# Ordering of GpSimd work against the joint normalisation root in the cross-attention phase

A Trainium2 kernel in raw Bass, reviewed for correctness before it was run.

## The reference

~~~python
import numpy as np
import jax
import jax.numpy as jnp
def _softmax(x, axis=-1):
    return jax.nn.softmax(x, axis=axis)
def _gelu(x):
    return jax.nn.gelu(x, approximate=True)
def _silu(x):
    return jax.nn.silu(x)
def _sigmoid(x):
    return jax.nn.sigmoid(x)
def _layernorm(x, axis=-1, eps=1e-05):
    m = jnp.mean(x, axis=axis, keepdims=True)
    v = jnp.var(x, axis=axis, keepdims=True)
    return (x - m) / jnp.sqrt(v + eps)
def _scatter_add(tgt, idx, src, axis=0):
    return tgt.at[idx].add(src)
def _segment_sum(src, seg, n):
    return jax.ops.segment_sum(src, seg, n)
kernel_name = 'mk_decoder_postln_d1_seqx_r4_3601ca'
def setup_inputs(seed: int=0):
    np.random.seed(seed)
    _w = jnp.asarray
    def _rec_inputs():
        import jax
        import jax.numpy as jnp
        _rk = jax.random.key(seed)
        x = -0.0003929 + 0.9999 * jax.random.normal(jax.random.fold_in(_rk, 1), (16, 256, 256), jnp.float32)
        _lenS = 256 - jax.random.randint(jax.random.fold_in(_rk, 7), (16,), 0, max(1, 256 // 4) + 1, jnp.int32)
        _lenS2 = 120 - jax.random.randint(jax.random.fold_in(_rk, 8), (16,), 0, max(1, 120 // 4) + 1, jnp.int32)
        _ctx_768P = jax.random.normal(jax.random.fold_in(_rk, 11), (16, 16, 192), jnp.float32)
        _ctx_768c = jax.random.dirichlet(jax.random.fold_in(_rk, 511), 0.3 * jnp.ones((16,), jnp.float32), (16, 120))
        _ctx_768t = jnp.einsum('bsk,bkd->bsd', _ctx_768c, _ctx_768P)
        _ctx_768t = _ctx_768t * jax.lax.rsqrt(jnp.mean(jnp.square(_ctx_768t)) + 1e-12) * 0.953939
        ctx_768 = -0.00055796 + 0.999787 * (_ctx_768t + 0.3 * jax.random.normal(jax.random.fold_in(_rk, 611), (16, 120, 192), jnp.float32))
        return (x, ctx_768)
    x, ctx_768 = _rec_inputs()
    def _L0_attn_setup():
        import math
        import jax, jax.numpy as jnp
        import numpy as np
        L, D, H, F = (4, 256, 16, 1024)
        HD = D // H
        EPS = 1e-05
        def get_alibi_slopes(num_heads):
            closest = 2 ** math.floor(math.log2(num_heads))
            base = 2 ** (-2 ** (-(math.log2(closest) - 3)))
            slopes = base ** np.arange(1, closest + 1)
            if closest != num_heads:
                extra_base = 2 ** (-2 ** (-(math.log2(2 * closest) - 3)))
                extra = extra_base ** np.arange(1, 2 * (num_heads - closest) + 1, 2)
                slopes = np.concatenate([slopes, extra])
            return jnp.asarray(slopes, dtype=jnp.float32)
        def build_mask(num_heads, T):
            pos = jnp.arange(T)
            dist = pos[None, :] - pos[:, None]
            alibi = get_alibi_slopes(num_heads)[:, None, None] * dist[None]
            causal = jnp.where(dist > 0, -jnp.inf, 0.0).astype(jnp.float32)
            return causal[None] + alibi
        def layer_norm(x, w, b):
            mu = jnp.mean(x, axis=-1, keepdims=True)
            var = jnp.mean(jnp.square(x - mu), axis=-1, keepdims=True)
            return (x - mu) * jax.lax.rsqrt(var + EPS) * w + b
        def mha(x, mask, Wi, bi, Wo, bo):
            B, T, _ = x.shape
            qkv = x @ Wi.T + bi
            q, k, v = jnp.split(qkv, 3, axis=-1)
            q = q.reshape(B, T, H, HD).transpose(0, 2, 1, 3)
            k = k.reshape(B, T, H, HD).transpose(0, 2, 1, 3)
            v = v.reshape(B, T, H, HD).transpose(0, 2, 1, 3)
            scores = jnp.einsum('bhqd,bhkd->bhqk', q, k) / math.sqrt(HD)
            scores = scores + mask[None]
            attn = jax.nn.softmax(scores, axis=-1)
            out = jnp.einsum('bhqk,bhkd->bhqd', attn, v)
            out = out.transpose(0, 2, 1, 3).reshape(B, T, D)
            return out @ Wo.T + bo
        key = jax.random.key(seed)
        ks = jax.random.split(key, 13)
        s = 0.02
        inp = {'x': jax.random.normal(ks[0], (2, 512, D), dtype=jnp.float32), 'in_proj_w': jax.random.normal(ks[1], (L, 3 * D, D), dtype=jnp.float32) * s, 'in_proj_b': jnp.zeros((L, 3 * D), dtype=jnp.float32), 'out_proj_w': jax.random.normal(ks[2], (L, D, D), dtype=jnp.float32) * s, 'out_proj_b': jnp.zeros((L, D), dtype=jnp.float32), 'ffn1_w': jax.random.normal(ks[3], (L, F, D), dtype=jnp.float32) * s, 'ffn1_b': jnp.zeros((L, F), dtype=jnp.float32), 'ffn2_w': jax.random.normal(ks[4], (L, D, F), dtype=jnp.float32) * s, 'ffn2_b': jnp.zeros((L, D), dtype=jnp.float32), 'ln1_w': jnp.ones((L, D), dtype=jnp.float32), 'ln1_b': jnp.zeros((L, D), dtype=jnp.float32), 'ln2_w': jnp.ones((L, D), dtype=jnp.float32), 'ln2_b': jnp.zeros((L, D), dtype=jnp.float32), 'final_w': jnp.ones((D,), dtype=jnp.float32), 'final_b': jnp.zeros((D,), dtype=jnp.float32)}
        return inp
    _L0_attn_all = _L0_attn_setup()
    _L0_attn_in = {k: v for k, v in _L0_attn_all.items() if k in ('in_proj_w', 'in_proj_b', 'out_proj_w', 'out_proj_b', 'ffn1_w', 'ffn1_b', 'ffn2_w', 'ffn2_b', 'ln1_w', 'ln1_b', 'ln2_w', 'ln2_b', 'final_w', 'final_b')}
    del _L0_attn_all
    def _L0_xattn_setup():
        import jax, jax.numpy as jnp
        import numpy as np
        IMAGE_DIM = 256
        TEXT_DIM = 192
        NUM_HEADS = 16
        HEAD_DIM = IMAGE_DIM // NUM_HEADS
        key = jax.random.key(seed)
        ks = jax.random.split(key, 14)
        B, N, M = (4, 1024, 128)
        s_img = 1.0 / np.sqrt(IMAGE_DIM)
        s_txt = 1.0 / np.sqrt(TEXT_DIM)
        s_ff = 1.0 / np.sqrt(2 * IMAGE_DIM)
        return {'x': jax.random.normal(ks[0], (B, N, IMAGE_DIM), jnp.float32), 'y': jax.random.normal(ks[1], (B, M, TEXT_DIM), jnp.float32), 'Wq': jax.random.normal(ks[2], (IMAGE_DIM, IMAGE_DIM), jnp.float32) * s_img, 'bq': jax.random.normal(ks[3], (IMAGE_DIM,), jnp.float32) * s_img, 'Wk': jax.random.normal(ks[4], (TEXT_DIM, IMAGE_DIM), jnp.float32) * s_txt, 'bk': jax.random.normal(ks[5], (IMAGE_DIM,), jnp.float32) * s_txt, 'Wv': jax.random.normal(ks[6], (TEXT_DIM, IMAGE_DIM), jnp.float32) * s_txt, 'bv': jax.random.normal(ks[7], (IMAGE_DIM,), jnp.float32) * s_txt, 'W1': jax.random.normal(ks[8], (IMAGE_DIM, 2 * IMAGE_DIM), jnp.float32) * s_img, 'b1': jax.random.normal(ks[9], (2 * IMAGE_DIM,), jnp.float32) * s_img, 'W2': jax.random.normal(ks[10], (2 * IMAGE_DIM, IMAGE_DIM), jnp.float32) * s_ff, 'b2': jax.random.normal(ks[11], (IMAGE_DIM,), jnp.float32) * s_ff}
    _L0_xattn_all = _L0_xattn_setup()
    _L0_xattn_in = {k: v for k, v in _L0_xattn_all.items() if k in ('Wq', 'bq', 'Wk', 'bk', 'Wv', 'bv', 'W1', 'b1', 'W2', 'b2')}
    del _L0_xattn_all
    def _L0_ffn_setup():
        import jax, jax.numpy as jnp
        import numpy as np
        from jax import lax
        D = 256
        H = 1024
        E = 8
        TOPK = 2
        key = jax.random.key(seed)
        ks = jax.random.split(key, 7)
        s = 0.02
        return {'x': jax.random.normal(ks[0], (2, 512, D), dtype=jnp.float32), 'W1': jax.random.normal(ks[1], (E, D, H), dtype=jnp.float32) * s, 'b1': jnp.zeros((E, H), dtype=jnp.float32), 'W2': jax.random.normal(ks[2], (E, H, D), dtype=jnp.float32) * s, 'b2': jnp.zeros((E, D), dtype=jnp.float32), 'Wr': jax.random.normal(ks[3], (D, E), dtype=jnp.float32) * s, 'br': jnp.zeros((E,), dtype=jnp.float32)}
    _L0_ffn_all = _L0_ffn_setup()
    _L0_ffn_in = {k: v for k, v in _L0_ffn_all.items() if k in ('W1', 'b1', 'W2', 'b2', 'Wr', 'br')}
    del _L0_ffn_all
    return {'x': x, 'ctx_768': ctx_768, 'L0_attn_in_proj_w': _L0_attn_in['in_proj_w'], 'L0_attn_in_proj_b': _L0_attn_in['in_proj_b'], 'L0_attn_out_proj_w': _L0_attn_in['out_proj_w'], 'L0_attn_out_proj_b': _L0_attn_in['out_proj_b'], 'L0_attn_ffn1_w': _L0_attn_in['ffn1_w'], 'L0_attn_ffn1_b': _L0_attn_in['ffn1_b'], 'L0_attn_ffn2_w': _L0_attn_in['ffn2_w'], 'L0_attn_ffn2_b': _L0_attn_in['ffn2_b'], 'L0_attn_ln1_w': _L0_attn_in['ln1_w'], 'L0_attn_ln1_b': _L0_attn_in['ln1_b'], 'L0_attn_ln2_w': _L0_attn_in['ln2_w'], 'L0_attn_ln2_b': _L0_attn_in['ln2_b'], 'L0_attn_final_w': _L0_attn_in['final_w'], 'L0_attn_final_b': _L0_attn_in['final_b'], 'L0_xattn_Wq': _L0_xattn_in['Wq'], 'L0_xattn_bq': _L0_xattn_in['bq'], 'L0_xattn_Wk': _L0_xattn_in['Wk'], 'L0_xattn_bk': _L0_xattn_in['bk'], 'L0_xattn_Wv': _L0_xattn_in['Wv'], 'L0_xattn_bv': _L0_xattn_in['bv'], 'L0_xattn_W1': _L0_xattn_in['W1'], 'L0_xattn_b1': _L0_xattn_in['b1'], 'L0_xattn_W2': _L0_xattn_in['W2'], 'L0_xattn_b2': _L0_xattn_in['b2'], 'L0_ffn_W1': _L0_ffn_in['W1'], 'L0_ffn_b1': _L0_ffn_in['b1'], 'L0_ffn_W2': _L0_ffn_in['W2'], 'L0_ffn_b2': _L0_ffn_in['b2'], 'L0_ffn_Wr': _L0_ffn_in['Wr'], 'L0_ffn_br': _L0_ffn_in['br']}
def reference(x, ctx_768, L0_attn_in_proj_w, L0_attn_in_proj_b, L0_attn_out_proj_w, L0_attn_out_proj_b, L0_attn_ffn1_w, L0_attn_ffn1_b, L0_attn_ffn2_w, L0_attn_ffn2_b, L0_attn_ln1_w, L0_attn_ln1_b, L0_attn_ln2_w, L0_attn_ln2_b, L0_attn_final_w, L0_attn_final_b, L0_xattn_Wq, L0_xattn_bq, L0_xattn_Wk, L0_xattn_bk, L0_xattn_Wv, L0_xattn_bv, L0_xattn_W1, L0_xattn_b1, L0_xattn_W2, L0_xattn_b2, L0_ffn_W1, L0_ffn_b1, L0_ffn_W2, L0_ffn_b2, L0_ffn_Wr, L0_ffn_br):
    import jax
    import jax.numpy as jnp
    def _L0_attn_ref(x, in_proj_w, in_proj_b, out_proj_w, out_proj_b, ffn1_w, ffn1_b, ffn2_w, ffn2_b, ln1_w, ln1_b, ln2_w, ln2_b, final_w, final_b):
        import math
        import jax, jax.numpy as jnp
        import numpy as np
        L, D, H, F = (4, 256, 16, 1024)
        HD = D // H
        EPS = 1e-05
        def get_alibi_slopes(num_heads):
            closest = 2 ** math.floor(math.log2(num_heads))
            base = 2 ** (-2 ** (-(math.log2(closest) - 3)))
            slopes = base ** np.arange(1, closest + 1)
            if closest != num_heads:
                extra_base = 2 ** (-2 ** (-(math.log2(2 * closest) - 3)))
                extra = extra_base ** np.arange(1, 2 * (num_heads - closest) + 1, 2)
                slopes = np.concatenate([slopes, extra])
            return jnp.asarray(slopes, dtype=jnp.float32)
        def build_mask(num_heads, T):
            pos = jnp.arange(T)
            dist = pos[None, :] - pos[:, None]
            alibi = get_alibi_slopes(num_heads)[:, None, None] * dist[None]
            causal = jnp.where(dist > 0, -jnp.inf, 0.0).astype(jnp.float32)
            return causal[None] + alibi
        def layer_norm(x, w, b):
            mu = jnp.mean(x, axis=-1, keepdims=True)
            var = jnp.mean(jnp.square(x - mu), axis=-1, keepdims=True)
            return (x - mu) * jax.lax.rsqrt(var + EPS) * w + b
        def mha(x, mask, Wi, bi, Wo, bo):
            B, T, _ = x.shape
            qkv = x @ Wi.T + bi
            q, k, v = jnp.split(qkv, 3, axis=-1)
            q = q.reshape(B, T, H, HD).transpose(0, 2, 1, 3)
            k = k.reshape(B, T, H, HD).transpose(0, 2, 1, 3)
            v = v.reshape(B, T, H, HD).transpose(0, 2, 1, 3)
            scores = jnp.einsum('bhqd,bhkd->bhqk', q, k) / math.sqrt(HD)
            scores = scores + mask[None]
            attn = jax.nn.softmax(scores, axis=-1)
            out = jnp.einsum('bhqk,bhkd->bhqd', attn, v)
            out = out.transpose(0, 2, 1, 3).reshape(B, T, D)
            return out @ Wo.T + bo
        T = x.shape[1]
        mask = build_mask(H, T)
        for i in range(L):
            xn = layer_norm(x, ln1_w[i], ln1_b[i])
            x = x + mha(xn, mask, in_proj_w[i], in_proj_b[i], out_proj_w[i], out_proj_b[i])
            xn = layer_norm(x, ln2_w[i], ln2_b[i])
            h = jax.nn.gelu(xn @ ffn1_w[i].T + ffn1_b[i], approximate=False)
            x = x + (h @ ffn2_w[i].T + ffn2_b[i])
        return layer_norm(x, final_w, final_b)
    def _L0_xattn_ref(x, y, Wq, bq, Wk, bk, Wv, bv, W1, b1, W2, b2):
        import jax, jax.numpy as jnp
        import numpy as np
        IMAGE_DIM = 256
        TEXT_DIM = 192
        NUM_HEADS = 16
        HEAD_DIM = IMAGE_DIM // NUM_HEADS
        B, N, _ = x.shape
        M = y.shape[1]
        q = (x @ Wq + bq).reshape(B, N, NUM_HEADS, HEAD_DIM)
        k = (y @ Wk + bk).reshape(B, M, NUM_HEADS, HEAD_DIM)
        v = (y @ Wv + bv).reshape(B, M, NUM_HEADS, HEAD_DIM)
        scale = 1.0 / np.sqrt(HEAD_DIM)
        scores = jnp.einsum('bnhd,bmhd->bhnm', q, k) * scale
        attn = jax.nn.softmax(scores, axis=-1)
        out = jnp.einsum('bhnm,bmhd->bnhd', attn, v).reshape(B, N, IMAGE_DIM)
        h = jax.nn.relu(out @ W1 + b1)
        return h @ W2 + b2
    def _L0_ffn_ref(x, W1, b1, W2, b2, Wr, br):
        import jax, jax.numpy as jnp
        import numpy as np
        from jax import lax
        D = 256
        H = 1024
        E = 8
        TOPK = 2
        B, S, _ = x.shape
        xf = x.reshape(-1, D)
        logits = xf @ Wr + br
        topv, _ = lax.top_k(logits, TOPK)
        thresh = topv[:, TOPK - 1:TOPK]
        masked = jnp.where(logits >= thresh, logits, -jnp.inf)
        weights = jax.nn.softmax(masked, axis=-1)
        h = jax.nn.gelu(jnp.einsum('td,edh->eth', xf, W1) + b1[:, None, :], approximate=False)
        expert_out = jnp.einsum('eth,ehd->etd', h, W2) + b2[:, None, :]
        out = jnp.einsum('etd,te->td', expert_out, weights)
        return out.reshape(B, S, D)
    x = _layernorm(x + _L0_attn_ref(x, L0_attn_in_proj_w, L0_attn_in_proj_b, L0_attn_out_proj_w, L0_attn_out_proj_b, L0_attn_ffn1_w, L0_attn_ffn1_b, L0_attn_ffn2_w, L0_attn_ffn2_b, L0_attn_ln1_w, L0_attn_ln1_b, L0_attn_ln2_w, L0_attn_ln2_b, L0_attn_final_w, L0_attn_final_b), axis=-1)
    x = _layernorm(x + _L0_xattn_ref(x, ctx_768, L0_xattn_Wq, L0_xattn_bq, L0_xattn_Wk, L0_xattn_bk, L0_xattn_Wv, L0_xattn_bv, L0_xattn_W1, L0_xattn_b1, L0_xattn_W2, L0_xattn_b2), axis=-1)
    x = _layernorm(x + _L0_ffn_ref(x, L0_ffn_W1, L0_ffn_b1, L0_ffn_W2, L0_ffn_b2, L0_ffn_Wr, L0_ffn_br), axis=-1)
    return x
_drawn_inputs = setup_inputs
def setup_inputs(seed=0):
    import zlib
    import numpy as np
    out = dict(_drawn_inputs(seed))
    spreads = {'L0_attn_in_proj_b': (0.0, 0.1),
     'L0_attn_out_proj_b': (0.0, 0.1),
     'L0_attn_ffn1_b': (0.0, 0.1),
     'L0_attn_ffn2_b': (0.0, 0.1),
     'L0_attn_ln1_w': (1.0, 0.6),
     'L0_attn_ln1_b': (0.0, 0.603),
     'L0_attn_ln2_w': (1.0, 0.6),
     'L0_attn_ln2_b': (0.0, 0.519),
     'L0_attn_final_w': (1.0, 0.2),
     'L0_attn_final_b': (0.0, 0.1),
     'L0_ffn_b1': (0.0, 0.318),
     'L0_ffn_b2': (0.0, 0.1),
     'L0_ffn_br': (0.0, 0.1)}
    factors = {'L0_xattn_bq': 4.662, 'L0_xattn_bk': 8.0}
    for name, (base, spread) in spreads.items():
        noise = np.random.default_rng([zlib.crc32(name.encode()), seed]).standard_normal(out[name].shape)
        drawn = base * np.exp(spread * noise) if base else spread * noise
        out[name] = jnp.asarray(drawn.astype(out[name].dtype))
    for name, factor in factors.items():
        out[name] = (out[name] * factor).astype(out[name].dtype)
    return out
~~~

## The kernel before

This version passed the check below.

Parts that the change does not touch are left out, as marked.

~~~python
from contextlib import ExitStack
import concourse.bass as bass
from concourse import mybir
ALU = mybir.AluOpType
ACT = mybir.ActivationFunctionType
AX = mybir.AxisListType
F32 = mybir.dt.float32
F16 = mybir.dt.float16
BF16 = mybir.dt.bfloat16
P = 128
D = 256
KD = D // P
B, T = 16, 256
N_TOK = B * T
GT = 512
NG = N_TOK // GT
TT = GT // P
GB = GT // T
L = 4
H, HD = 16, 16
F = 1024
KF = F // P
C = 4
S, E_CTX = 120, 192
F2 = 512
KF2 = F2 // P
E = 8
EPS = 1e-5
WS = 64.0
R_MAX = 63
# ... lines 31 to 56 left out
NEWTON = 3
NORM_STEPS = 2 * TT + 3 + 3 * NEWTON
# ... lines 59 to 117 left out
class CrossStart:
    LAG = 5
    NORMS = 3
    SPLITS = ((0, 3 * KD * D), (3 * KD * D, 3 * KD * D + KD * F2), (3 * KD * D + KD * F2, 3 * KD * D + 2 * KD * F2 + KD * E))
    def __init__(self, sb, sem, shared, dram):
# ... lines 123 to 147 left out
        self.stats_in = [sig(f"stats{i}", TT) for i in range(self.NORMS)]
        self.rooted = sig("rooted", n + 3 + 3 * NEWTON)
        self.zf, self.mix, self.z1 = sig("zf", TT), sig("mix", 3), sig("z1", TT)
    def load_constants(self, sp):
# ... lines 152 to 181 left out
    def joint_root(self, dve, n):
        stats, mean_var, var, square, slope, half, root, rooted = (
            self.stats, self.mean_var, self.var, self.square, self.slope, self.half, self.root, self.rooted)
        for i, g in enumerate((n, n - 1, n - self.LAG)):
            if 0 <= g < NG:
                dve.wait_ge(self.stats_in[i].sem, self.stats_in[i].after(g))
                part_from_wait(dve, self.shared["dve_gate"])
        for t in range(self.NORMS * TT):
            dve.bn_aggr(mean_var[:, t, :], stats[:, t, :]).then_inc(rooted.sem, 1)
        k = self.NORMS * TT
        dve.wait_ge(rooted.sem, rooted.after(n, k))
        dve.tensor_scalar(var[:, :], mean_var[:, :, 1], EPS, None, ALU.add).then_inc(rooted.sem, 1)
        dve.wait_ge(rooted.sem, rooted.after(n, k + 1))
        dve.tensor_scalar(half[:, :], var[:, :].bitcast(mybir.dt.int32), 1, None, ALU.logical_shift_right)\
           .then_inc(rooted.sem, 1)
        dve.wait_ge(rooted.sem, rooted.after(n, k + 2))
        dve.tensor_scalar(root[0][:, :].bitcast(mybir.dt.int32), half[:, :], -1.0, float(0x5F3759DF),
                          ALU.mult, ALU.add).then_inc(rooted.sem, 1)
        for i in range(NEWTON):
            k += 3
            y, new = root[i % 2], root[(i + 1) % 2]
            dve.wait_ge(rooted.sem, rooted.after(n, k))
            dve.tensor_tensor(square[:, :], y[:, :], y[:, :], ALU.mult).then_inc(rooted.sem, 1)
            dve.wait_ge(rooted.sem, rooted.after(n, k + 1))
            dve.scalar_tensor_tensor(slope[:, :], square[:, :], -0.5, var[:, :], ALU.mult, ALU.mult)\
               .then_inc(rooted.sem, 1)
            dve.wait_ge(rooted.sem, rooted.after(n, k + 2))
            dve.scalar_tensor_tensor(new[:, :], slope[:, :], 1.5, y[:, :], ALU.add, ALU.mult)\
               .then_inc(rooted.sem, 1)
    def scale_tiles(self, dve, i, n, src, out, done):
        rstd = self.root[NEWTON % 2]
        dve.wait_ge(self.rooted.sem, self.rooted.after(n))
        for t in range(TT):
            at = i * TT + t
# ... lines 216 to 240 left out
def decoder(nc, sb, sem, psum, shared, dram):
    x, ident, ident16, QS, KS, VS = (shared[k] for k in ("x", "ident", "ident16", "QS", "KS", "VS"))
    W, M, SC, O = psum["W"], psum["M"], psum["S"], psum["O"]
    start = shared["start"]
    END_OF = L * NG - 1
    CH = 512
    PARTS = {"qkv": range(0, 3), "o": range(3, 4), "f1": range(4, 8), "f2": range(8, 12)}
    NCH = 12
    assert KD * (3 * D + D + F) + KF * D == CH * NCH and KD * 3 * D == 3 * CH and KD * F == 4 * CH
    NRAW = 4
# ... lines 251 to 261 left out
    AHEAD_COLS = 8
    qbias = sb("qbias", [P, 2], F32)
    COL = {"qkb": 0, "ln1w": 4, "ln1b": 6, "ln2w": 8, "ln2b": 10, "f1b": 12}
    HALF = P // 2
# ... lines 266 to 269 left out
    QK = shared["QK"]
# ... lines 271 to 287 left out
    ST = 3
# ... lines 289 to 303 left out
    R = len(W)
    READERS = {
# ... lines 306 to 309 left out
    ROUND = {"T1": 1, "QK": 1, "MT0": 1, "MT1": 1, "V": 0, "MT2": 0, "MT3": 0, "OS": -1, "OT": -1, "OP": -1,
# ... lines 311 to 321 left out
    PRE, HEAD, SECOND = tiles_of(True, False, False, False), tiles_of(True, True, False, False), \
        tiles_of(True, True, True, False)
    STEADY, LAST = tiles_of(True, True, True, True), tiles_of(False, True, True, True)
    TAIL, END = tiles_of(False, False, True, True), tiles_of(False, False, False, True)
    BEFORE = {id(PRE): [], id(HEAD): [PRE], id(SECOND): [HEAD], id(STEADY): [SECOND, STEADY],
# ... lines 327 to 914 left out
    def _(dve):
        for s in (w_lo, qb_ready, ln1_steps, z1, xl1, mx_in, rd_in, on_in, ol, xo, ln2_steps, z2, xl2, y_x, h_l[1],
                  *start.stats_in, start.rooted, start.zf, start.z1):
            dve.sem_inc(s.sem, s.credit())
        dve.wait_ge(value_cols_in, 16)
# ... lines 920 to 1172 left out
def cross(nc, sb, sem, psum, shared, dram):
    x, ident, ident16, QS, KS, VS = (shared[k] for k in ("x", "ident", "ident16", "QS", "KS", "VS"))
    W, M, SC, O = psum["W"], psum["M"], psum["S"], psum["O"]
# ... lines 1176 to 1205 left out
    CH = GB
    CS = 4 * S
# ... lines 1208 to 1218 left out
    A = first_weight_blocks(shared)
    A_ORDER = (2, 1, 4, 7, 5, 6, 3)
# ... lines 1221 to 1225 left out
    R = len(W)
    READERS = {"T1": [(xh1, 1), (xl1, 1)], "V": [(v_f, GB)], "QK": [(qk_f, 1), (qk_h, 1)], "MT": [(mrow_in, 1)],
# ... lines 1228 to 1231 left out
    BODIES = range(-4, NG + 3)
    ORDER = (
# ... lines 1234 to 1238 left out
    TILES = [(stage, n + off, k) for n in BODIES for stage, off, k in ORDER if has(n + off)]
    AT = {tile: i for i, tile in enumerate(TILES)}
# ... lines 1241 to 1693 left out
    def _(dve):
# ... lines 1695 to 1710 left out
                              M.rearrange("p (r x) -> p r x", r=2)[:, :, 0:CS].rearrange("p r (i q k) -> p r i q k", i=2, q=2),
                              AX.X, ALU.max, negate=True).then_inc(mx_in.sem, 1)
        def outputs(n, t):
            dve.wait_ge(OS_ps.sem, OS_ps.after(n, t + 1))
            if t == 0:
                dve.wait_ge(OT_ps.sem, OT_ps.after(n - 1))
            bank = work("OS", n, t)[:, :].rearrange("p (h d) -> p h d", h=H)
            dve.reciprocal(rden[:, t, :], bank[:, :, HD]).then_inc(rd_in.sem, 1)
            dve.wait_ge(rd_in.sem, rd_in.after(n, t + 1))
            dve.tensor_tensor(On[:, t, :].rearrange("p (h d) -> p h d", h=H), bank[:, :, 0:HD],
                              rden[:, t, :].unsqueeze(2).to_broadcast([P, H, HD]), ALU.mult)\
               .then_inc(on_in.sem, 1)
        def outputs_low(n, k):
            dve.wait_ge(oh.sem, oh.after(n, k + 1))
            dve.scalar_tensor_tensor(oT[1][:, k, :], work("OT", n, k)[:, :], value_col[k], oT[0][:, k, :],
                                     ALU.add, ALU.subtract).then_inc(ol.sem, 1)
        def residual(n, k):
            if k == 0:
                dve.wait_ge(z1b.sem, z1b.after(n))
            dve.wait_ge(Y_ps.sem, Y_ps.after(n, k + 1))
            part = x[:, bass.ds(n * TT + 2 * k, 2), :].rearrange("p t d -> p (t d)")
            dve.scalar_tensor_tensor(part, work("Y", n, k)[:, :], 1.0 / WS, part, ALU.mult, ALU.add)\
               .then_inc(y_in.sem, 1)
        def last_stats(n):
            dve.wait_ge(y_in.sem, y_in.after(n))
            start.tile_stats(dve, 2, start.x_tiles(n))
        def last_scaled(n):
            start.scale_tiles(dve, 2, n + start.LAG, start.x_tiles(n), start.x_tiles(n), z2)
        def last_low(n, k):
            dve.wait_ge(xf2.sem, xf2.after(n, k + 1))
            dve.tensor_tensor(xT[1][1][:, k, :], work("T2", n, k)[:, :], xT[1][0][:, k, :], ALU.subtract)\
               .then_inc(xl2.sem, 1)
        def router_chosen(n):
            dve.wait_ge(R_ps.sem, R_ps.after(n))
            dve.scalar_tensor_tensor(logit[:, :, :], work("R", n, 0)[:, 0:TT * E].rearrange("p (t e) -> p t e", t=TT),
                                     1.0 / WS, router_bias.unsqueeze(1).to_broadcast([P, TT, E]),
                                     ALU.mult, ALU.add).then_inc(route.sem, 1)
            dve.wait_ge(route.sem, route.after(n, 1))
            part_from_wait(dve, shared["dve_gate"])
            for t in range(TT):
                dve.max(top[:, t, :], logit[:, t, :]).then_inc(route.sem, 1)
            dve.wait_ge(route.sem, route.after(n, TT + 1))
            dve.tensor_tensor(less[:, :, :], logit[:, :, :], top[:, :, 0:1].to_broadcast([P, TT, E]), ALU.subtract)\
               .then_inc(route.sem, 1)
            dve.tensor_tensor(chosen[:, :, :], logit[:, :, :], top[:, :, 1:2].to_broadcast([P, TT, E]), ALU.is_ge)\
               .then_inc(route.sem, 1)
        def router_weights(n):
            dve.wait_ge(route.sem, route.after(n, TT + 3))
            dve.wait_ge(powers.sem, powers.after(n))
            dve.tensor_tensor(power[:, :, :], power[:, :, :], chosen[:, :, :], ALU.mult).then_inc(route.sem, 1)
            dve.wait_ge(route.sem, route.after(n, TT + 4))
            dve.tensor_reduce(total[:, :], power[:, :, :], AX.X, ALU.add).then_inc(route.sem, 1)
            dve.wait_ge(route.sem, route.after(n, TT + 5))
            dve.reciprocal(total[:, :], total[:, :]).then_inc(route.sem, 1)
            dve.wait_ge(route.sem, route.after(n, TT + 6))
            dve.tensor_tensor(power[:, :, :], power[:, :, :], total[:, :].unsqueeze(2).to_broadcast([P, TT, E]),
                              ALU.mult).then_inc(route.sem, 1)
            dve.wait_ge(route.sem, route.after(n, TT + 7))
            for scale, dst in ((1.0, weight), (1.0 / WS, weight_ws)):
                for t in range(TT):
                    dve.tensor_scalar(dst[:, :].rearrange("p (e n) -> p n e", e=E)[:, bass.ds(n * TT + t, 1), :],
                                      power[:, t:t + 1, :], scale, None, ALU.mult)
        def first_weights_low(p):
            i = A_ORDER.index(p)
            dve.wait_ge(s_e_hi, i + 1)
            dve.scalar_tensor_tensor(expert_half(shared, 1)[:, p - 1, :], A[p], WS, expert_half(shared, 0)[:, p - 1, :],
                                     ALU.mult, ALU.subtract).then_inc(s_e_lo, 1)
        def first_weights_sum(p):
            dve.wait_ge(s_e_raw[0], 16)
            i = (7, 5, 6, 3).index(p)
            if i > 0:
                dve.wait_ge(s_e_sum, i)
            if p in (6, 3):
                dve.wait_ge(s_e_lo, {6: 2, 3: 1}[p])
            first_weight_sum(dve, A, p).then_inc(s_e_sum, 1)
        for n in BODIES:
            if has(n):
                maxima(n, 0, 1)
            if n == NG + 2:
                first_weights_sum(6)
            if has(n - 3):
                last_low(n - 3, 0)
            if has(n + 2) and n + 2 > 1:
                start.first_scaled(dve, n + 2)
            if has(n - 3):
                last_low(n - 3, 1)
            if n == NG + 2:
                first_weights_sum(3)
                first_weights_low(5)
            if n == NG + 1:
                for p in A_ORDER[0:3]:
                    first_weights_low(p)
            if has(n - 2):
                residual(n - 2, 0)
            if n == NG + 1:
                first_weights_sum(7)
                first_weights_sum(5)
            if has(n + 3) and n + 3 > 2:
                start.first_stats(dve, n + 3)
            if has(n):
                maxima(n, 1, 0)
            if has(n - 2):
                residual(n - 2, 1)
            if has(n - 1):
                outputs(n - 1, 0)
            if has(n):
                maxima(n, 1, 1)
            if has(n + 1):
                sum_low(n + 1, 0)
            if has(n - 3):
                router_chosen(n - 3)
            if has(n - 1):
                outputs(n - 1, 1)
            if has(n):
                maxima(n, 2, 0)
            if has(n - 1):
                outputs(n - 1, 2)
                outputs(n - 1, 3)
            if has(n):
                maxima(n, 2, 1)
            if has(n + 1):
                sum_low(n + 1, 1)
            if has(n - 1):
                outputs_low(n - 1, 0)
                outputs_low(n - 1, 1)
            if has(n):
                maxima(n, 3, 0)
            if has(n - 2):
                last_stats(n - 2)
            if has(n + 2) and n + 2 > 0:
                start.sum_stats(dve, n + 2)
            if has(n):
                maxima(n, 3, 1)
            if 1 < n + 3 < NG + start.LAG:
                start.joint_root(dve, n + 3)
            if has(n - 2):
                last_scaled(n - 2)
            if has(n + 2) and n + 2 > 0:
                sum_scaled(n + 2)
            if has(n + 1):
                maxima(n + 1, 0, 0)
            if n == 0:
                start.outputs_low(dve)
            if has(n - 3):
                router_weights(n - 3)
    @block.gpsimd
    def _(pool):
        for s in (ctx_l, qk_l, h_l, z1b):
            pool.sem_inc(s.sem, s.credit())
        pool.wait_ge(s_const, 16 * 3)
        def add_bias(n):
            pool.wait_ge(z1.sem, z1.after(n))
            pool.tensor_tensor(x[:, bass.ds(n * TT, TT), :], z[1][:, :, :], row["b2"].unsqueeze(1)
                               .to_broadcast([P, TT, D]), ALU.add).then_inc(z1b.sem, 1)
        def context_low(n):
            pool.wait_ge(ctx_h.sem, ctx_h.after(n))
            pool.tensor_tensor(ctx[n % 2][1][:, :, :], ctx32[:, :, :], ctx[n % 2][0][:, :, :], ALU.subtract)\
                .then_inc(ctx_l.sem, 1)
        def hidden_low(n, m):
            pool.wait_ge(h_h.sem, h_h.after(n, m + 1))
            pool.wait_ge(h_f.sem, h_f.after(n, m + 1))
            if m == 0:
                pool.wait_ge(Y_ps.sem, Y_ps.after(n - 1))
            pool.tensor_tensor(hT[1][:, m, :], h32[:, m, :], hT[0][:, m, :], ALU.subtract).then_inc(h_l.sem, 1)
        def first_pair_sum(p):
            if p == 5:
                pool.wait_ge(O_ps.sem, O_ps.after(NG - 1))
                pool.wait_ge(shared["first_x"], 16)
            wait(pool, x_sum, 0, X_SUM[p] - 1)
            if p == 6:
                wait(pool, x_lo[1], 0, 1)
            if p == 4:
                wait(pool, x_lo[0], 0, 2)
            pair_sum(pool, B, p).then_inc(x_sum.sem, 1)
        def first_pair_low(p):
            wait(pool, x_hi, 0, X_AT[p])
            pool.tensor_tensor(xB[1][:, p - 1, :], B[p], xB[0][:, p - 1, :], ALU.subtract)\
                .then_inc(x_lo[0 if p in X_LOW[0] else 1].sem, 1)
        def query_key_low(n, m):
            pool.wait_ge(qk_h.sem, qk_h.after(n, m + 1))
            pool.wait_ge(qk_f.sem, qk_f.after(n, m + 1))
            if m % 2 == 0:
                pool.wait_ge(heads_in[m // 2].sem, heads_in[m // 2].after(n - 1))
            width = GT if m % 2 == 0 else GB * S
            pool.tensor_tensor(QK[1][:, m, 0:width], qk32[:, m % 2, 0:width], QK[0][:, m, 0:width],
                               ALU.subtract).then_inc(qk_l.sem, 1)
        for n in BODIES:
            if has(n) and n > 1:
                start.add_first(pool, n, 0)
            if has(n) and n > 1:
                start.add_first(pool, n, 1)
                start.add_first(pool, n, 2)
            if n == NG + 2:
                first_pair_sum(5)
                first_pair_sum(7)
            if has(n - 3):
                hidden_low(n - 3, 0)
            if has(n - 1):
                query_key_low(n - 1, 0)
                query_key_low(n - 1, 1)
                add_bias(n - 1)
            if has(n - 3):
                hidden_low(n - 3, 1)
                hidden_low(n - 3, 2)
                hidden_low(n - 3, 3)
            if n == NG + 2:
                for p in (3, 1, 2):
                    first_pair_low(p)
                first_pair_sum(6)
                first_pair_sum(4)
                for p in (5, 7, 6, 4):
                    first_pair_low(p)
            if has(n - 1):
                query_key_low(n - 1, 2)
                query_key_low(n - 1, 3)
            if has(n):
                context_low(n)
    block_ctx.close()
def expert_raw(shared, i):
    return shared["PR"][i].rearrange("p s n -> p (s n)")[:, 0:KD * F]
QUARTER = F // 2
assert QUARTER == GT
def blocks_of(at):
    return {(k, c): at[:, k, c * QUARTER:(c + 1) * QUARTER] for k in range(KD) for c in range(2)}
PRODUCTS = 7
def first_weight_blocks(shared):
    own = blocks_of(expert_raw(shared, 0).rearrange("p (k n) -> p k n", k=KD))
    s3 = shared["PR"][0].rearrange("p s n -> p (s n)")[:, KD * F:KD * F + QUARTER]
    return {1: own[0, 0], 2: own[1, 0], 4: own[1, 1], 5: own[0, 1], 6: own[0, 0], 3: own[1, 0], 7: s3}
def first_weight_sum(engine, A, p):
    out, a, b, op = {7: (A[7], A[1], A[5], ALU.subtract), 5: (A[5], A[5], A[4], ALU.add),
                     6: (A[6], A[5], A[1], ALU.subtract), 3: (A[3], A[2], A[6], ALU.subtract)}[p]
    return engine.tensor_tensor(out, a, b, op)
X_ORDER = (1, 2, 5, 3, 7, 6, 4)
X_AT = {p: i + 1 for i, p in enumerate(X_ORDER)}
X_SUM = {5: 1, 7: 2, 6: 3, 4: 4}
X_LOW = ((1, 2, 5), (3, 7, 6, 4))
def pair_blocks(shared):
    own = blocks_of(shared["stage"])
    t1 = shared["PR"][0].rearrange("p s n -> p (s n)")[:, KD * F + QUARTER:KD * F + 2 * QUARTER]
    return {1: own[0, 0], 2: own[1, 0], 3: own[1, 1], 5: t1, 7: own[0, 1], 6: own[1, 1], 4: own[1, 0]}
def pair_sum(engine, B, p):
    out, a, b = {5: (B[5], B[7], B[1]), 7: (B[7], B[3], B[7]), 6: (B[6], B[3], B[5]), 4: (B[4], B[2], B[6])}[p]
    return engine.tensor_tensor(out, a, b, ALU.subtract)
def first_pair_half(shared, h):
    at = shared["spare"][:, :].bitcast(F16)[:, h * PRODUCTS * GT:(h + 1) * PRODUCTS * GT]
    return at.rearrange("p (i n) -> p i n", i=PRODUCTS)
def expert_half(shared, h):
    at = (shared["QS"], shared["KS"])[h].rearrange("p j n -> p (j n)")[:, 0:PRODUCTS * QUARTER]
    return at.rearrange("p (i n) -> p i n", i=PRODUCTS)
def experts(nc, sb, sem, banks, shared, dram, out):
    x, weight, weight_ws = shared["x"], shared["expert_weight"], shared["expert_weight_ws"]
    HB, YB = banks[0:4], banks[4:8]
    NP, NI = NG // 2, KF // 2
    ROUNDS = E * NP * NI
    PT = 2 * TT
    w1 = [[expert_half(shared, h) for h in range(2)], [sb(f"e_w1_{h}", [P, PRODUCTS, QUARTER], F16) for h in range(2)]]
    w2_even = shared["VS16"].rearrange("p (h k n) -> p h k n", h=2, k=KF)
    w2 = [[w2_even[:, h] for h in range(2)], [sb(f"e_w2_{h}", [P, KF, D], F16) for h in range(2)]]
    w2_raw = expert_raw(shared, 1).rearrange("p (k n) -> p k n", k=KF)
    A = first_weight_blocks(shared)
    stage = shared["stage"]
    B = pair_blocks(shared)
    own_x = [sb(f"e_xB{h}", [P, NP - 1, PRODUCTS, GT], F16) for h in range(2)]
    xB = [[first_pair_half(shared, h), *(own_x[h][:, p] for p in range(NP - 1))] for h in range(2)]
    b1 = sb("e_b1", [P, E, KF], F32)
    b2 = [sb(f"e_b2_{i}", [P, 1, D], F32) for i in range(2)]
    PLACE = ((0, 0), (1, 1), (0, 1), (1, 0))
    h32 = [sb(f"e_h32_{i}", [P, 4, GT], F32) for i in range(2)]
    common = sb("e_common", [P, GT], F32)
    scaled = sb("e_scaled", [P, D], F32)
    hT = [[sb(f"e_hT{i}_{h}", [P, 2, 2 * GT], F16) for h in range(2)] for i in range(2)]
    z = stage.rearrange("p k (a d) -> p (k a) d", d=D)
    stats, mean_var = sb("e_stats", [P, PT, 6], F32), sb("e_mean_var", [P, PT, 2], F32)
    var, square, slope = (sb(f"e_{name}", [P, PT], F32) for name in ("var", "square", "slope"))
    half_bits = sb("e_half_bits", [P, PT], mybir.dt.int32)
    root = [sb(f"e_root{i}", [P, PT], F32) for i in range(2)]
    shift = sb("e_shift", [P, PT], F32)
    def count(name, per, unit=1, of=None):
        return Count(None if of else sem("e_" + name), per, unit, shared["spent"][of] if of else None)
    s_b1, b2_in = sem("e_b1_in"), [count(f"b2_in{i}", 1, 16) for i in range(2)]
    raw_in = [count(f"raw_in{i}", 1, 16) for i in range(2)]
    w_sum, w1_hi, w1_lo = count("w_sum", 4), count("w1_hi", PRODUCTS), count("w1_lo", PRODUCTS)
    w2_hi, w2_lo, first_lo = count("w2_hi", 4), count("w2_lo", 4), count("first_lo", 7)
    stage_in, x_sum, x_hi = count("stage_in", 1, 16), count("x_sum", 4), count("x_hi", PRODUCTS)
    x_lo = [count(f"x_lo{i}", len(X_LOW[i])) for i in range(2)]
    P_ps, snap, added = count("P_ps", PRODUCTS, of="H_ps"), count("snap", 1), count("added", 7)
    h_f, h_h, h_l = (count(name, 4, of=name) for name in ("h_f", "h_h", "h_l"))
    Y_ps, y_x = count("Y_ps", PT // 2, of="Y_ps"), count("y_x", PT, of="y_x")
    bias_x, bias_last = count("bias_x", PT, of="xo"), count("bias_last", 2 * PT, of="xf2")
    NORM = 2 * PT + 3 + 3 * NEWTON + 1
    steps, z_in, z_out = count("steps", NORM), [count(None, TT, of=f"z{i + 1}") for i in range(2)], count("z_out", 2, 16)
    P_ORDER = (1, 2, 6, 7, 5, 3, 4)
    P_AT = {p: i + 1 for i, p in enumerate(P_ORDER)}
    SUM_OF = {2: 1, 6: 2, 7: 3, 5: 5, 3: 6, 4: 7}
    BLOCK_SUM = (1, 5, 6, 7)
    def bank_of(r, p):
        return HB[(r * PRODUCTS + P_AT[p] - 1) % len(HB)]
    T_ORDER = tuple(range(TT, PT)) + tuple(range(TT))
    A_ORDER = (2, 1, 4, 5, 6, 3, 7)
    A_AT = {p: i + 1 for i, p in enumerate(A_ORDER)}
    A_SUM = {7: 1, 5: 2, 6: 3, 3: 4}
    def place(r):
        return r // (NP * NI), r // NI % NP, r % NI
    def y_bank(tile):
        return YB[tile // 2][:, tile % 2 * D:(tile % 2 + 1) * D]
    block_ctx = ExitStack()
    block = block_ctx.enter_context(nc.Block())
    @block.sync
    def _(sp):
        sp.dma_start(b1[:, :, :], dram["expert_b1"]).then_inc(s_b1, 16)
        def load_bias(e):
            wait(sp, bias_x, (e - 2) * NP + NP - 1)
            sp.dma_start(b2[e % 2][:, 0, :], dram["expert_b2"][e * D:(e + 1) * D].partition_broadcast(P))\
              .then_inc(b2_in[e % 2].sem, 16)
        def load_first(e):
            if e == 1:
                wait(sp, first_lo, 0, 3)
            else:
                wait(sp, w1_lo, e - 2)
            sp.dma_start(expert_raw(shared, 0), dram["expert_weights"][e, :, 0:KD * F]).then_inc(raw_in[0].sem, 16)
        def load_second(e):
            if e == 1:
                wait(sp, first_lo, 0)
            else:
                wait(sp, w2_lo, e - 2)
            sp.dma_start(expert_raw(shared, 1), dram["expert_weights"][e, :, KD * F:]).then_inc(raw_in[1].sem, 16)
        def load_pair(p):
            for s in x_lo:
                wait(sp, s, p - 2)
            sp.dma_start(stage[:, :, :], dram["xT_f32"][:, :, p * 2 * GT:(p + 1) * 2 * GT]).then_inc(stage_in.sem, 16)
        load_pair(1)
        load_bias(0)
        load_bias(1)
        load_first(1)
        load_second(1)
        load_pair(2)
        load_pair(3)
        for e in range(2, E):
            load_first(e)
            load_second(e)
            load_bias(e)
        rows = out.rearrange("b t d -> (b t) d")
        for p in range(NP):
            for g in (1, 0):
                wait(sp, z_in[1 - g], p)
                at = (2 * p + g) * GT
                sp.dma_start(rows[at:at + GT].rearrange("(t p) d -> p t d", p=P), z[:, g * TT:(g + 1) * TT, :])\
                  .then_inc(z_out.sem, 16)
        sp.wait_ge(z_out.sem, z_out.upto(NP - 1))
    @block.tensor
    def _(pe):
        def product(r, p):
            e, pair, i = place(r)
            if e == 0 and i == 0:
                of = 0 if p in X_LOW[0] else 1
                wait(pe, x_lo[of], pair - 1, X_LOW[of].index(p) + 1)
            if i == 0 and pair == 0:
                if e > 0:
                    wait(pe, w1_lo, e - 1, A_AT[p])
                elif p in (6, 7, 3):
                    wait(pe, first_lo, 0, (6, 7, 3).index(p) + 1)
            before = r * PRODUCTS + P_AT[p] - 1 - len(HB)
            of, was = before // PRODUCTS, P_ORDER[before % PRODUCTS]
            if was == 1:
                wait(pe, snap, of)
            else:
                wait(pe, added, of, SUM_OF[was])
            for n, (a, b) in enumerate(((0, 0), (0, 1), (1, 0))):
                last = pe.matmul(bank_of(r, p), w1[e % 2][a][:, p - 1, i * P:(i + 1) * P], xB[b][pair][:, p - 1, :],
                                 start=n == 0, stop=n == 2)
            last.then_inc(P_ps.sem, 1)
        def outputs(r, u):
            if r < 0:
                return
            e, pair, i = place(r)
            tile = T_ORDER[u]
            if i == 0:
                wait(pe, y_x, r // NI - 1, (u | 1) + 1)
                if u == 0 and pair == 0:
                    if e > 0:
                        wait(pe, w2_lo, e - 1)
                    else:
                        wait(pe, first_lo, 0)
            if u % TT == 0:
                wait(pe, h_l, r, 3 if u == 0 else 4)
            for f in range(2):
                for n, (a, b) in enumerate(((0, 0), (0, 1), (1, 0))):
                    last = pe.matmul(y_bank(tile), hT[r % 2][a][:, f, tile * P:(tile + 1) * P],
                                     w2[e % 2][b][:, i + f * NI, :], start=i == f == n == 0 and u % 2 == 0,
                                     stop=i == NI - 1 and f == 1 and n == 2 and u % 2 == 1)
            if i == NI - 1 and u % 2 == 1:
                last.then_inc(Y_ps.sem, 1)
        for r in range(ROUNDS):
            product(r, 1)
            product(r, 2)
            product(r, 6)
            outputs(r - 1, 0)
            product(r, 7)
            outputs(r - 1, 1)
            product(r, 5)
# ... lines 2112 to 2380 left out
def build(nc, dram, out):
    with ExitStack() as ctx:
        def sem(name):
            return ctx.enter_context(nc.semaphore(name))
        def sb(name, shape, dt):
            return ctx.enter_context(nc.sbuf_tensor(name, shape, dt))
        M, SC = (ctx.enter_context(nc.psum_tensor(name, [P, 2 * GT], F32)) for name in ("maxima_pair", "scores_pair"))
        rest = [ctx.enter_context(nc.psum_tensor(f"bank{i}", [P, GT], F32)) for i in range(4)]
# ... lines 2389 to 2402 left out
        dram = {**dram, "xT_f32": nc.dram_tensor("xT_f32", (P, KD, N_TOK), F32, kind="Internal").ap()}
        with ExitStack() as att:
            def sa(name, shape, dt):
                return att.enter_context(nc.sbuf_tensor(name, shape, dt))
# ... lines 2407 to 2420 left out
            with ExitStack() as own:
                decoder(nc, lambda *a: own.enter_context(nc.sbuf_tensor(*a)), sem, psum, shared, dram)
            with ExitStack() as own:
                cross(nc, lambda *a: own.enter_context(nc.sbuf_tensor(*a)), sem, psum, shared, dram)
        with ExitStack() as own:
            experts(nc, lambda *a: own.enter_context(nc.sbuf_tensor(*a)), sem, banks, shared, dram, out)
# ... lines 2427 to 2485 left out
def kernel(**inputs):
# ... lines 2487 to 2491 left out
    for name, a in {**laid_out(inputs), **constants()}.items():
        a = np.ascontiguousarray(a)
        arrays[f"in_{name}"] = a
        dram[name] = nc.dram_tensor(f"in_{name}", a.shape, mybir.dt.from_np(a.dtype), kind="ExternalInput").ap()
    out = nc.dram_tensor("out", (B, T, D), F32, kind="ExternalOutput").ap()
# ... lines 2497 to 2500 left out
~~~

## The change

The cross-attention phase runs a software pipeline in which VectorE computes one joint inverse square root per body for three layer norms, while GpSimd adds residuals and biases and forms low halves of split operands. The change makes GpSimd wait for the body's joint root before it runs `add_bias` and the low-half subtractions behind it. The aim is to keep large two-input GpSimd operations off the shared SBUF ports while VectorE goes through its chain of small dependent root steps. The guard copies the range in which VectorE issues `joint_root(dve, n + 3)`.

~~~diff
--- before.py
+++ after.py
@@ -1907,8 +1907,11 @@
                 hidden_low(n - 3, 0)
             if has(n - 1):
                 query_key_low(n - 1, 0)
                 query_key_low(n - 1, 1)
+            if 1 < n + 3 < NG + start.LAG:
+                pool.wait_ge(start.rooted.sem, start.rooted.after(n + 3))
+            if has(n - 1):
                 add_bias(n - 1)
             if has(n - 3):
                 hidden_low(n - 3, 1)
                 hidden_low(n - 3, 2)
~~~

## The check

The check is the build for the chip, then a run in the instruction-level simulator with its race detector on. The run must end, and the outputs must be finite and agree with the reference within bounds. The ways it can end:

A. it passes
B. a data race: two accesses to the same memory (SBUF, PSUM or DRAM) that nothing orders, a PSUM bank conflict among them
C. a semaphore race: a wait that different increments can meet, or an increment or clear that is not ordered with a wait and can change what the wait sees
D. deadlock or hang: instructions wait on each other for ever, whether the build finds the cycle, the simulator stops, or the run times out
E. NaN or inf turns up in an output or on the way
F. wrong values: finite, but they differ from the reference by more than the check allows
G. a read of memory that was never written or still holds another tile's data, or an access out of bounds
H. the build refuses the kernel: no space, an operand or instruction that the hardware rules do not allow, or a check of the builder such as low-precision accumulation
I. the chip stops the program with an error

## The review, before the run

The change adds no write, buffer or increment. It adds one wait in GpSimd's in-order stream, `pool.wait_ge(start.rooted.sem, start.rooted.after(n + 3))`. The questions are whether the count is reachable and whether anything that leads to it sits behind the wait.

**Count.** `rooted` is declared with `n + 3 + 3 * NEWTON` steps. `joint_root` issues `NORMS * TT` = 12 `bn_aggr`, then 3 steps, then 9 Newton steps, so 24 per group, which agrees. With NG = 8 and LAG = 5 the guard admits n = -1 to 9. This is the same range in which VectorE calls `joint_root(dve, n + 3)`, for groups 2 to 12. The value is right, and only VectorE is seen to raise the semaphore. A second waiter on a monotone count adds no semaphore race.

**Memory.** `z[1]`, `x`, `hT[1]`, `QK[1]` and `ctx` keep their existing waits. A later start on GpSimd cannot remove an ordering, so no new race or unwritten read appears. Operands and numerics are unchanged.

**Progress is the place that deserves the least trust.** The body number n is not the same moment on both engines.
- VectorE handles early work for group n + 2 in body n: `start.first_scaled(dve, n + 2)`, `start.sum_stats(dve, n + 2)`, `sum_scaled(n + 2)`.
- GpSimd handles group n in body n: `start.add_first(pool, n, 0)` to `(pool, n, 2)`.
- GpSimd body n + 2 therefore feeds VectorE body n, so GpSimd's label must run about two bodies ahead.

Trip n = -1: GpSimd waits for `rooted.after(2)`. That root needs `stats_in[0].after(2)` and `stats_in[1].after(1)`. The loop's `n > 1` guard on `add_first` and `n + 3 > 2` on `first_stats` put the sums of groups 0 and 1 and the first statistics up to group 2 before this loop. No GpSimd work of this loop is needed, so this wait should be met.

Trip n = 0: GpSimd waits for `rooted.after(3)`.
- `joint_root(dve, 3)` loops over `(n, n - 1, n - self.LAG)` and so waits for `stats_in[1].after(2)`.
- Those statistics come from `start.sum_stats(dve, 2)` in VectorE body 0.
- They are taken over the sum formed by `start.add_first(pool, 2, 0..2)`. The body of `sum_stats` is not shown, but `mix` has 3 increments per group and there are three `add_first` calls, so it must wait on that.
- `add_first` for group 2 is issued in GpSimd body 2, behind the wait in body 0.

GpSimd body 0 waits for a root that needs GpSimd body 2. This is a cycle.

Other paths close the same loop:
- `context_low(0)` ends GpSimd body 0, behind the wait. The key projection for group 0 needs the low half of the context. `maxima(0, 0, 0)` is in VectorE body -1, before `joint_root(dve, 3)`.
- `query_key_low(0, ...)` is in GpSimd body 1, although group 0's maxima are due in VectorE bodies -1 and 0.
- `hidden_low(0, 1)` to `(0, 3)` would come in GpSimd body 3 behind `rooted.after(6)`, made in VectorE body 3. VectorE body 2 must first pass `residual(0, 0)`, which waits on `Y_ps`. That product contracts over all four hidden chunks.

**Could something release it?** The start-up `sem_inc(s.sem, s.credit())` on `rooted` aligns its count. If it satisfied group 3 early it would also break the existing `scale_tiles` waits. Groups 0 and 1 are the only roots outside this loop, so `joint_root(3)` exists only in VectorE body 0. The engine queue is in order, so `add_first` for group 2 cannot overtake the wait.

`add_bias` itself would tolerate some delay: `z1b` for group n - 1 is wanted only by `residual(n - 1, 0)` in VectorE body n + 1. The trouble is everything queued behind it.

Chances: A 3%, B 1%, C 2%, D 92%, E 0%, F 1%, G 0%, H 1%, I 0%.

Forecast: D.

## The result

The version deadlocked.

~~~text
DeadlockException: Deadlock detected!
simulate(): machine quiescent with 18 timeline(s) still parked — deadlock:
  core 0 I-33584: parked on SemWait { wait: SyncWait { sync_type: semaphore, id: 190, ant_name: Some("c_ctx_l"), wait_mode: sem_ge_imm, wait_value: Some(2), wait_reg: None }, receive_overhead_ns: 0 }
  core 0 I-33934: parked on DeviceAcquire { device: Engine { engine: PE, component: WAIT_STAGE }, role: OTHER, parts: DeviceParts { mask: 65535, mode: 0 } }
  core 0 I-33934: parked on SemWait { wait: SyncWait { sync_type: semaphore, id: 190, ant_name: Some("c_ctx_l"), wait_mode: sem_ge_imm, wait_value: Some(2), wait_reg: None }, receive_overhead_ns: 29 }
  core 0 I-33935: parked on DeviceAcquire { device: Engine { engine: PE, component: WAIT_STAGE }, role: OTHER, parts: DeviceParts { mask: 65535, mode: 0 } }
  core 0 I-33936: parked on DeviceAcquire { device: Engine { engine: PE, component: WAIT_STAGE }, role: OTHER, parts: DeviceParts { mask: 65535, mode: 0 } }
  core 0 I-33937: parked on DeviceAcquire { device: Engine { engine: PE, component: WAIT_STAGE }, role: OTHER, parts: DeviceParts { mask: 65535, mode: 0 } }
  core 0 I-33938: parked on DeviceAcquire { device: Engine { engine: PE, component: WAIT_STAGE }, role: OTHER, parts: DeviceParts { mask: 65535, mode: 0 } }
  core 0 I-33939: parked on DeviceAcquire { device: Engine { engine: PE, component: WAIT_STAGE }, role: OTHER, parts: DeviceParts { mask: 65535, mode: 0 } }
  core 0 I-33942: parked on DeviceAcquire { device: Engine { engine: PE, component: WAIT_STAGE }, role: OTHER, parts: DeviceParts { mask: 65535, mode: 0 } }
  core 0 I-37170: parked on SemWait { wait: SyncWait { sync_type: semaphore, id: 193, ant_name: Some("c_QK_ps"), wait_mode: sem_ge_imm, wait_value: Some(6), wait_reg: None }, receive_overhead_ns: 8 }
  core 0 I-37172: parked on DeviceAcquire { device: Engine { engine: Activation, component: WAIT_STAGE }, role: OTHER, parts: DeviceParts { mask: 65535, mode: 0 } }
  core 0 I-38171: parked on SemWait { wait: SyncWait { sync_type: semaphore, id: 185, ant_name: Some("c_z1b"), wait_mode: sem_ge_imm, wait_value: Some(2), wait_reg: None }, receive_overhead_ns: 11 }
  core 0 I-39474: parked on SemWait { wait: SyncWait { sync_type: semaphore, id: 116, ant_name: Some("c_rooted"), wait_mode: sem_ge_imm, wait_value: Some(120), wait_reg: None }, receive_overhead_ns: 8 }
  Core 0: PL waits for DVE, DVE waits for PL.
[cut]
~~~

## The repair

A later version passed the same check. Against the failing version:

~~~diff
--- before.py
+++ after.py
@@ -1902,20 +1902,20 @@
                 start.add_first(pool, n, 2)
             if n == NG + 2:
                 first_pair_sum(5)
                 first_pair_sum(7)
             if has(n - 3):
                 hidden_low(n - 3, 0)
             if has(n - 1):
                 query_key_low(n - 1, 0)
                 query_key_low(n - 1, 1)
-            if 1 < n + 3 < NG + start.LAG:
-                pool.wait_ge(start.rooted.sem, start.rooted.after(n + 3))
+            if has(n - 1) and n + 1 < NG + start.LAG:
+                pool.wait_ge(start.rooted.sem, start.rooted.after(n + 1))
             if has(n - 1):
                 add_bias(n - 1)
             if has(n - 3):
                 hidden_low(n - 3, 1)
                 hidden_low(n - 3, 2)
                 hidden_low(n - 3, 3)
             if n == NG + 2:
                 for p in (3, 1, 2):
                     first_pair_low(p)
~~~

## Why

**The fault.** It lies in the added lines `if 1 < n + 3 < NG + start.LAG:` and `pool.wait_ge(start.rooted.sem, start.rooted.after(n + 3))`. They use VectorE's body number in GpSimd's stream. VectorE does the early norm work for group n + 2 in body n, while GpSimd serves group n in body n. GpSimd's body n + 2 therefore feeds VectorE's body n.

**Code order on VectorE.** Body -1 runs `joint_root(dve, 2)`, then `sum_scaled(1)`, then `maxima(0, 0, 0)`. `joint_root(dve, 3)` comes only in body 0.

**Code order on GpSimd.** Body -1 waits for `rooted.after(2)`, which VectorE can give. Body 0 waits for `rooted.after(3)`, and `context_low(0)` ends that body. `add_bias(0)`, the first increment of `z1b` apart from the start-up credit, is in body 1. `add_first` for group 2 is in body 2.

**The cycle.** The tool says `PL waits for DVE, DVE waits for PL.` GpSimd is parked on `c_rooted`, value 120. The other GpSimd-fed waits shown are two on `c_ctx_l`, at I-33584 (engine not named) and at PE's I-33934, and one on `c_z1b`, value 2, at I-38171. That last id lies between Activation's and GpSimd's, and the `dve` block stands before the `gpsimd` block, so the wait is taken to be VectorE's.

The only waiter on `z1b` in the printed code is `residual`, and it cannot be the one. VectorE reaches `residual(m, 0)` in body m + 2, after `joint_root(m + 4)`. A GpSimd still waiting for a later root would be in body m + 2 or beyond, past `add_bias(m)`.

The waiter is thus in left-out lines. The likely place is `sum_scaled`: `add_bias` reads `z[1][:, :, :]` with no group index, so the buffer's next writer must wait for the previous reader. On that reading, VectorE in body -1 waits at `sum_scaled(1)` for `add_bias(0)`. That call is behind GpSimd's body-0 wait for `joint_root(dve, 3)`, which is behind `sum_scaled(1)`.

**The numbers.** One group of `rooted` is 12 + 3 + 9 = 24 steps, and 120 is five groups. With a one-group start-up credit, that is `after(3)`, and `z1b` 2 and `ctx_l` 2 are both `after(0)`. Without a credit each would be one group later. The code order favours the first: group 4 would need `joint_root(dve, 3)` done, and with it, apparently, `add_first` for group 2. The definition of `after` is left out, so this remains an inference.

PE, parked on `c_ctx_l`, waits for `context_low(0)` behind the same GpSimd wait. Activation, parked on `c_QK_ps`, waits for PE. At this stop both are victims, though the `context_low` edge could close a loop of its own.

**The repair.** The line that cures it is `start.rooted.after(n + 1)`. GpSimd body n now waits for `joint_root(n + 1)`, from VectorE body n - 2. Where group n exists (n below 8), that root takes group n's sum statistics, and the `add_first` calls that this loop makes for group n stand at the head of GpSimd body n, before the wait. In VectorE body n - 2, `sum_scaled(n)` follows that root, so `add_bias(n - 1)` behind the wait is in time. Waiting for group n + 2 would close the same loop again (not run).

The guard `has(n - 1)` limits the wait to bodies 1 to 8, where `add_bias` runs. It also skips body 0, where group 1 has no root in this loop. `n + 1 < NG + start.LAG` is then always true, because 9 < 13. The unchanged second `if has(n - 1):` plays no part.

The wait remains and the run passes, so this is a cure and not a silenced check.

**Not settled.** The bodies of `sum_scaled` and `sum_stats` and the definition of `after` are left out. No run shows whether removing the `z1b` edge alone would have moved the stop to the `add_first` or `context_low` edge. No timing is shown.

## On a chip

It would hang on a chip too: both engines take their instructions in order, and each waits for a semaphore that only a later instruction of the other raises. The Trainium skill's page "Debugging Trainium Hangs" lists an unsatisfiable set of semaphore waits among the causes of kernel hangs, and the code shows no other producer. No chip run is shown.

## The review in hindsight

The forecast was right. The deciding step was to see that "the body number n is not the same moment on both engines" and to place GpSimd about two bodies ahead. It then passed trip -1 and stopped at trip 0 with `rooted.after(3)`, which fits the value 120.

One step was wrong: "`z1b` for group n - 1 is wanted only by `residual(n - 1, 0)` in VectorE body n + 1." The tool shows a wait on `c_z1b` that, by the argument above, is VectorE's, so `add_bias` was the edge at which VectorE stopped and not a call that tolerates delay.

"Only" was taken from the one printed waiter. The printed `add_bias` reads `z[1][:, :, :]` without a group index, which suggests a single buffer whose next writer must wait for this read. `sum_scaled(n + 2)` is the likely writer; its body is left out, so the exact wait could not have been read.

The first cycle it named, through `add_first` for group 2, follows from the order of the calls if `sum_stats`, whose body is left out, waits for `add_first`. It lies further along VectorE's stream than the place where VectorE stopped.

## What to carry to other kernels

When a wait is added to one engine's software-pipelined loop, do not copy the index from the loop of the engine that signals. For the first few trips, write down which body of each engine makes the signal and which holds the wait. Then check every increment that stands behind the new wait in the in-order stream: none may be needed by the signalling engine, directly or through another engine, before it gives the awaited signal. Count buffer-release signals among these, such as a reader's increment that frees a single buffer.
